# A change to a kernel

A Trainium2 kernel in raw Bass. Each change is traced through the code before it is run; then its result is given, and at the end why.

## The inputs

The reference program's inputs, by name, type and shape:

~~~text
x: float32 [3125, 256]
src: int32 [50000]
dst: int32 [50000]
edge_type_16: int32 [50000]
edge_weight1: float32 [50000, 1]
L0_gnn_w1: float32 [16, 128, 2, 2]
L0_gnn_loop_w1: float32 [256, 256]
L0_gnn_b1: float32 [256]
L0_gnn_w2: float32 [16, 128, 2, 2]
L0_gnn_loop_w2: float32 [256, 256]
L0_gnn_b2: float32 [256]
L0_ffn_Wr: float32 [256, 8]
L0_ffn_br: float32 [8]
L0_ffn_W1: float32 [8, 256, 256]
L0_ffn_b1: float32 [8, 256]
L0_ffn_g1: float32 [8, 256]
L0_ffn_be1: float32 [8, 256]
L0_ffn_m1: float32 [8, 256]
L0_ffn_v1: float32 [8, 256]
L0_ffn_W2: float32 [8, 256, 256]
L0_ffn_b2: float32 [8, 256]
L0_ffn_g2: float32 [8, 256]
L0_ffn_be2: float32 [8, 256]
L0_ffn_m2: float32 [8, 256]
L0_ffn_v2: float32 [8, 256]
L0_ffn_Wo: float32 [8, 256, 256]
L0_ffn_bo: float32 [8, 256]
L1_gnn_W1: float32 [256, 256]
L1_gnn_b1: float32 [256]
L1_gnn_W2: float32 [256, 256]
L1_gnn_att_src: float32 [256]
L1_gnn_att_dst: float32 [256]
L1_gnn_b2: float32 [256]
L1_ffn_Wr: float32 [256, 8]
L1_ffn_br: float32 [8]
L1_ffn_W1: float32 [8, 256, 512]
L1_ffn_b1: float32 [8, 512]
L1_ffn_W2: float32 [8, 512, 256]
L1_ffn_b2: float32 [8, 256]
L1_ffn_gamma: float32 [256]
L1_ffn_beta: float32 [256]
L2_gnn_W_self: float32 [256, 256]
L2_gnn_W_neigh: float32 [256, 256]
L2_ffn_Wg: float32 [256, 8]
L2_ffn_bg: float32 [8]
L2_ffn_W1: float32 [8, 256, 1024]
L2_ffn_b1: float32 [8, 1024]
L2_ffn_W2: float32 [8, 1024, 256]
L2_ffn_b2: float32 [8, 256]
L3_gnn_W1: float32 [256, 256]
L3_gnn_a1_src: float32 [4, 64]
L3_gnn_a1_dst: float32 [4, 64]
L3_gnn_b1: float32 [256]
L3_gnn_ln_g: float32 [256]
L3_gnn_ln_b: float32 [256]
L3_gnn_W2: float32 [256, 256]
L3_gnn_a2_src: float32 [1, 256]
L3_gnn_a2_dst: float32 [1, 256]
L3_gnn_b2: float32 [256]
L3_ffn_attention_mask: float32 [8, 1, 1, 256]
L3_ffn_wr: float32 [256, 1]
L3_ffn_br: float32 [1]
L3_ffn_w1: float32 [256, 1024]
L3_ffn_b1: float32 [1024]
L3_ffn_w2: float32 [1024, 256]
L3_ffn_b2: float32 [256]
~~~

## The kernel

This version passes the check below. Parts that the changes do not touch are left out, as marked.

~~~python
from contextlib import ExitStack
import numpy as np
import concourse.bass as bass
from concourse import mybir
ALU = mybir.AluOpType
ACT = mybir.ActivationFunctionType
AX = mybir.AxisListType.X
F32 = mybir.dt.float32
BF16 = mybir.dt.bfloat16
I32 = mybir.dt.int32
U32 = mybir.dt.uint32
F16 = mybir.dt.float16
U16 = mybir.dt.uint16
P = 128
# ... lines 15 to 17 left out
NPT = 125
NT = N // NPT
# ... lines 20 to 25 left out
KT = 440
NG = KT // G
RING = 5
UN = 5
GW = UN * NPT
# ... lines 31 to 35 left out
TB = 256
NB_X = 32
# ... lines 38 to 41 left out
        self.eng, self.sem, self.n = eng, sem, 0
# ... lines 43 to 55 left out
    for sem in sems:
# ... lines 57 to 61 left out
        self.eng, self.sem, self.i, self.per, self.n = eng, sem, i, per, 0
# ... lines 63 to 73 left out
class Phase:
    def __init__(self, nc, tag):
        self.nc, self.tag, self.ctx, self.sems = nc, tag, ExitStack(), []
# ... lines 77 to 85 left out
    def sb(self, name, shape, dt=F32):
        return self.ctx.enter_context(self.nc.sbuf_tensor(f"{self.tag}_{name}", shape, dt))
    def sem(self, name):
        self.sems.append(self.ctx.enter_context(self.nc.semaphore(f"{self.tag}_{name}")))
        return self.sems[-1]
    def by_rows(self, name, n):
        return [Net.ctx.enter_context(self.nc.semaphore(f"{self.tag}_{name}{h}")) for h in range(n)]
# ... lines 93 to 136 left out
def sort_edges(K, rec, addr):
    nc = K.nc
    with Phase(nc, "sort") as ph:
# ... lines 140 to 160 left out
        def _(sp):
# ... lines 162 to 169 left out
            slots = K.rec_dram[0:KT * P, :].rearrange("(p k) c -> p k c", p=P)
            sp.dma_start(slots, rec_sb[:, :, :]).then_inc(defaults, 16)
# ... lines 172 to 258 left out
def edge_rows(K):
    nc = K.nc
    with Phase(nc, "edge_rows") as ph:
# ... lines 262 to 282 left out
        def _(sp):
            slots = K.rec_dram[0:KT * P, :].rearrange("(p k) c -> p k c", p=P)
            sp.dma_start(rec_sb[:, :, :], slots).then_inc(loaded, 16)
# ... lines 286 to 288 left out
def relation_tables(K, tag, w_name, loop_name, pre, pre_steps, norm, scatter=None):
    nc = K.nc
    with Phase(nc, tag) as ph:
        loaded, prep, dchain = ph.sem("loaded"), ph.sem("prep"), ph.sem("dchain")
        s_pre, s_tr, s_xt, s_mm = ph.sem("pre"), ph.sem("tr"), ph.sem("xt"), ph.sem("mm")
# ... lines 294 to 299 left out
        bias = ph.sb("bias", [P, D])
# ... lines 301 to 312 left out
        def _(sp):
# ... lines 314 to 318 left out
            sp.dma_start(bias[:, :], K.inp["L0_gnn_b1"].partition_broadcast(P)).then_inc(loaded, 16)
# ... lines 320 to 334 left out
        def _(dve):
# ... lines 336 to 362 left out
            def rows(it, u):
# ... lines 364 to 366 left out
                pre(dve, turn, it * UN + u, u, xin[:, u, :], mv, bias).then_inc(s_pre, 1)
# ... lines 368 to 422 left out
        def _(pe):
# ... lines 424 to 433 left out
            with pe.Fori(0, NT // UN) as it:
                turn_rows(it, 0)
                for u in range(UN):
# ... lines 437 to 440 left out
                    for q in range(NQ - 1):
# ... lines 442 to 446 left out
                        pe.matmul(K.ps[:, banks[q % 4], :], xt[:, u, c, :],
                                  diag[:, c, rg * 4:rg * 4 + 4, :].rearrange("p r f -> p (r f)"),
                                  start=True, stop=True).then_inc(s_mm, 1)
                    for c in range(DC):
                        mm = pe.matmul(K.ps[:, 6, 0:D], xt[:, u, c, :], w_loop[:, c, :], start=c == 0, stop=c == DC - 1)
                    mm.then_inc(s_mm, 1)
def edge_sum_cells(K, tag, table, rows, weights, first, many):
# ... lines 454 to 457 left out
    with Phase(nc, tag) as ph:
        s_zeroed, s_hot, s_mm, s_free = (ph.sem(n) for n in ("zeroed", "hot", "mm", "free"))
        s_one, s_out, moved, stored = (ph.sem(n) for n in ("one", "out", "moved", "stored"))
# ... lines 461 to 479 left out
        def _(pool):
            pool.iota(columns_i, [[CW, CROWS], [1, CW]], base=0, channel_multiplier=0).then_inc(s_columned, 1)
            for g in range(NG):
                b = g % RING
                if g >= RING:
                    pool.wait_ge(s_mm, (g - RING + 1) * G + 1)
                for u in range(G):
                    k = g * G + u
                    pool.indirect_dma_start(rows_in[:, b, u, :], None, table,
                                            bass.IndirectOffsetOnAxis(rows[:, k:k + 1], 0)).then_inc(gathered[b], 16)
        @block.vector
        def _(dve):
# ... lines 492 to 500 left out
            for g in range(NG):
                b = g % RING
                if g >= RING:
                    dve.wait_ge(s_mm, (g - RING + 1) * G + 1)
# ... lines 505 to 513 left out
        def _(act):
# ... lines 515 to 521 left out
            for t in range(NT):
# ... lines 523 to 527 left out
                act.copy(K.acc[:, t, 0:D], sums(side)).then_inc(s_out, 1)
                for j in range(whole):
                    act.copy(stage[:, j * 4:j * 4 + 4, u, :], cells(side, j).rearrange("p (s n) -> p s n", n=NPT)).then_inc(s_out, 1)
                if rest:
                    act.copy(stage[:, whole * 4:many, u, :], others(side).rearrange("p (s n) -> p s n", n=NPT)).then_inc(s_out, 1)
                act.wait_ge(s_out, (t + 1) * outs)
# ... lines 534 to 539 left out
        def _(sp):
            for g in range(NT // UN):
                sp.wait_ge(s_out, (g + 1) * UN * outs)
# ... lines 543 to 546 left out
        def _(pe):
            pe.sem_inc(s_mm, 1)
            pe.sem_inc(s_free, 2)
            pe.wait_ge(s_zeroed, 2 * outs)
            for g in range(NG):
# ... lines 552 to 556 left out
                for q, tile in enumerate(tiles):
                    side = tile % 2
                    hold(pe, s_free, tile + 1)
                    for u in range(q * PAIR, q * PAIR + PAIR):
# ... lines 561 to 566 left out
                        pe.matmul(K.ps[:, bass.ds(side * 4 + 3, 1), 0:D].rearrange("p a n -> p (a n)"), hot[:, b, u, :], rows_in[:, b, u, :],
                                  start=False, stop=True, skip_group_check=True).then_inc(s_mm, 1)
def dense_sum(K, tag, rows, masks=False):
    nc = K.nc
    with Phase(nc, tag) as ph:
        s_wide, s_mm, s_out, s_bits, s_tr, s_flip = (ph.sem(n) for n in ("wide", "mm", "out", "bits", "tr", "flip"))
# ... lines 573 to 596 left out
        def _(act):
            act.sem_inc(s_mm, UN)
            with act.Fori(0, NT // UN) as g:
# ... lines 600 to 604 left out
                for u in range(UN):
                    hold(act, s_mm, (g + 1) * NT + UN)
                    act.copy(K.acc[0:NPT, g * UN + u, 0:D], K.ps[0:NPT, u, 0:D]).then_inc(s_out, 1)
# ... lines 608 to 638 left out
        def _(pe):
            pe.sem_inc(s_out, 1)
            pe.sem_inc(s_flip, 1)
            with pe.Fori(0, NT // UN) as g:
                for s in range(NT):
# ... lines 644 to 650 left out
                    mm.then_inc(s_mm, 1)
# ... lines 652 to 657 left out
def node_pass(K, tag, w_names, vectors, pre, norm=None, post=None, act_post=None, pool_post=None, keep_xt=False,
              keep_xn=False, gates=None, cols=0, scores=None, relu=False, early=None, ones_cols=None):
    nc = K.nc
    heads, src_name, dst_name = scores if scores is not None else (0, None, None)
# ... lines 662 to 665 left out
    with Phase(nc, tag) as ph:
        loaded, s_stats, s_aggr, s_var, s_rstd, s_inv = (ph.sem(n) for n in ("loaded", "stats", "aggr", "var", "rstd", "inv"))
        s_half, s_pre, s_tr, s_xt, s_mm = (ph.sem(n) for n in ("half", "pre", "tr", "xt", "mm"))
        s_post, s_apost, s_ppost, s_w, s_exp, s_sum = (ph.sem(n) for n in ("post", "apost", "ppost", "w", "exp", "sum"))
# ... lines 670 to 678 left out
        tools.logits, tools.marked, tools.top = (ph.sb(n, [P, NT, 8]) for n in ("logits", "marked", "top"))
# ... lines 680 to 714 left out
        def _(dve):
# ... lines 716 to 737 left out
            def weigh_vectors():
                dve.wait_ge(loaded, n_loads)
                f = D // heads
                for j, name in enumerate((src_name, dst_name)):
                    dve.tensor_tensor(prod[:, j, :, :], w_sb[:, :, 0:D], vec[name][:, :].unsqueeze(1).to_broadcast([P, DC, D]),
                                      ALU.mult).then_inc(s_w, 1)
                dve.wait_ge(s_w, 2)
                for j in range(2):
                    for c in range(DC):
                        dve.tensor_reduce(w_sb[:, c, D + j * heads:D + (j + 1) * heads],
                                          prod[:, j, c, :].rearrange("p (h f) -> p h f", h=heads), AX, ALU.add).then_inc(s_w, 1)
            def use(i):
                if gates is not None:
                    dve.wait_ge(s_mm, (i + 1) * UN)
# ... lines 752 to 775 left out
        def _(act):
# ... lines 777 to 782 left out
            for t in range(NT + LAG):
                if norm is not None and t % UN == 0 and 0 < t // UN < NT // UN - 1:
                    root(t // UN + 1)
                if t < NT:
                    act.wait_ge(s_tr, t + 1)
                    if products and not keep_xt and t >= XB:
                        act.wait_ge(s_mm, t - XB + 1)
                    source = ps_t(t).rearrange("p (c f) -> p c f", c=DC)
                    if relu:
                        act.activation(turned(t), source, ACT.Relu).then_inc(s_xt, 1)
                    else:
                        act.copy(turned(t), source).then_inc(s_xt, 1)
                if has_act and t >= LAG:
                    act.wait_ge(s_mm, t - LAG + 1)
# ... lines 797 to 810 left out
        def _(pe):
# ... lines 812 to 822 left out
            if scores is not None:
                pe.wait_ge(s_w, 2 + 2 * DC)
            for t in range(NT if products else 0):
# ... lines 826 to 833 left out
                mm.then_inc(s_mm, 1)
# ... lines 835 to 841 left out
class SoftmaxGates:
    exp = True
    def __init__(self, K, bias_name):
        self.K, self.bias_name = K, bias_name
# ... lines 846 to 851 left out
    def final(self, dve, link, ps, tools):
        logits, top = tools.logits[:, :, :], tools.top[:, :, 0]
        wide = [P, NT, 8]
        dve.tensor_tensor(logits, logits, top.unsqueeze(2).to_broadcast(wide), ALU.subtract).then_inc(tools.s_sum, 1)
# ... lines 856 to 859 left out
class TopTwoGates:
    exp = True
    def __init__(self, K, bias_name):
        self.K, self.bias_name = K, bias_name
    def batch(self, dve, link, i, ps, tools):
        tiles = range(i * UN, (i + 1) * UN)
        here = slice(i * UN, (i + 1) * UN)
# ... lines 867 to 873 left out
    def final(self, dve, link, ps, tools):
        logits, marked, top = tools.logits[:, :, :], tools.marked[:, :, :], tools.top[:, :, 0]
        wide = [P, NT, 8]
        dve.tensor_tensor(logits, logits, top.unsqueeze(2).to_broadcast(wide), ALU.subtract).then_inc(tools.s_sum, 1)
        dve.wait_ge(tools.s_exp, 1)
        link(dve.scalar_tensor_tensor(out=logits, in0=marked, scalar=-BIG, in1=logits, op0=ALU.is_equal, op1=ALU.mult))
# ... lines 880 to 885 left out
        self.K, self.bias_name = K, bias_name
# ... lines 887 to 891 left out
def dense_experts(K, tag):
# ... lines 893 to 896 left out
    with Phase(nc, tag) as ph:
        consts, prep, turned = ph.sem("consts"), ph.sem("prep"), ph.sem("turned")
        w_in = [ph.sem("w_in0"), ph.sem("w_in1")]
        s_one, s_h1, s_two, s_h2, s_out, s_add = (ph.sem(n) for n in ("one", "h1", "two", "h2", "out", "add"))
        s_bias, s_root = ph.sem("bias"), ph.sem("root")
# ... lines 902 to 911 left out
        B = {n: cst[:, i, :, :] for i, n in enumerate(order)}
# ... lines 913 to 917 left out
        def _(sp):
            for i, n in enumerate(order):
                rows = K.inp[f"L0_ffn_{n}"].rearrange("e (c p) -> (e c) p", p=P)
                dst = raw[i * ES:(i + 1) * ES, :] if i < 8 else raw2[(i - 8) * ES:(i - 7) * ES, :]
                sp.dma_start(dst, rows).then_inc(consts, 16)
            sp.dma_start(bo[:, :, :].rearrange("p e d -> p (e d)"),
                         K.inp["L0_ffn_bo"].rearrange("e d -> (e d)").partition_broadcast(P)).then_inc(consts, 16)
            with sp.Fori(0, NE // 2) as eo:
                for b in range(2):
                    ahead(sp, s_out, eo * (2 * NT) if b == 0 else eo * (2 * NT))
# ... lines 928 to 931 left out
        def _(dve):
# ... lines 933 to 947 left out
            with dve.Fori(0, NE) as e:
                with dve.Fori(0, NCH) as ch:
                    n = e * NT + ch * UN
                    for u in range(UN):
                        t = ch * UN + u
                        ahead(dve, s_out, n + u + 1)
# ... lines 954 to 957 left out
                        dve.scalar_tensor_tensor(out=K.x[:, t, :], in0=y[:, u % 2, :], scalar=K.gate[:, t, bass.ds(e, 1)],
                                                 in1=K.x[:, t, :], op0=ALU.mult, op1=ALU.add).then_inc(s_add, 1)
        @block.scalar
        def _(act):
# ... lines 962 to 966 left out
            with act.Fori(0, NE) as e:
                with act.Fori(0, NCH) as ch:
                    n = e * (NCH * 4) + ch * 4
                    for h in range(2):
                        for c in range(DC):
                            hold(act, s_one, n + h * 2 + c + 1)
                            ahead(act, s_two, n if h == 0 else n)
                            act.activation(h1[:, h, c, :], ps_one[h][c], ACT.Relu, bias=B["be1"][:, bass.ds(e, 1), c],
                                           scale=B["g1"][:, bass.ds(e, 1), c]).then_inc(s_h1, 1)
                    for h in range(2):
                        for c in range(DC):
                            ahead(act, s_two, n + h * 2 + c + 1)
                            ahead(act, s_out, e * NT + ch * UN)
                            act.activation(h2[:, c, h * HF:(h + 1) * HF], ps_two[h][c], ACT.Relu,
                                           bias=B["be2"][:, bass.ds(e, 1), c],
                                           scale=B["g2"][:, bass.ds(e, 1), c]).then_inc(s_h2, 1)
        @block.tensor
        def _(pe):
            start(pe, s_two, s_out)
# ... lines 986 to 989 left out
            with pe.Fori(0, NE // 2) as eo:
                for b in range(2):
                    hold(pe, w_in[b], (eo + 1) * 48)
                    with pe.Fori(0, NCH) as ch:
# ... lines 994 to 1012 left out
                        for u in range(UN):
# ... lines 1014 to 1019 left out
                            mm.then_inc(s_out, 1)
def heads_of(ap, heads):
    f = D // heads
    return ap[:, 0:heads * (f + 1)].rearrange("p (h f) -> p h f", h=heads)
def ones_of(K, heads):
    f = D // heads
    return K.acc[:, :, 0:heads * (f + 1)].rearrange("p t (h f) -> p t h f", h=heads)[:, :, :, f]
def attention_rows(K, heads):
    f = D // heads
    def act_post(act, t, ps, tools):
        return act.copy(heads_of(K.acc[:, t, :], heads)[:, :, 0:f], ps[:, 0:D].rearrange("p (h f) -> p h f", h=heads))
    return act_post
class AttentionInput:
    CELLS, MASKS = 3, 3
    def __init__(self, K, tag, scope):
        nc = K.nc
        self.K = K
        self.s_cell, self.s_mask = ([Net.ctx.enter_context(nc.semaphore(f"{tag}_{n}{b}")) for b in range(many)]
                                    for n, many in (("cell", self.CELLS), ("mask", self.MASKS)))
        self.cell = scope.enter_context(nc.sbuf_tensor(f"{tag}_cell", [P, self.CELLS, UN * GW + 1], U16))
        self.masks = scope.enter_context(nc.sbuf_tensor(f"{tag}_masks", [P, self.MASKS, N + 1], BF16))
# ... lines 1041 to 1043 left out
    def cell_in(self, sp, i):
        b, g, q = i % self.CELLS, i // UN % (NT // UN), i % UN
        sp.dma_start(self.cell[:, b, 0:UN * GW].rearrange("p (s n) -> p s n", n=GW),
# ... lines 1047 to 1052 left out
def dense_attention(K, tag, given, heads, loops, bias_name, relu=False, to_aux=False):
    nc = K.nc
    f, NG5 = D // heads, NT // UN
    NGR = heads * NG5
    NB, LOOKS = NGR * UN, heads * NT
    RB, CB3, MB = 4, given.CELLS, given.MASKS
    BAND = 4 * NPT
    W = f + 1
    across = W <= P
    MM, OUTS = (2, 2) if across else (UN, 2 * UN)
    def looks_by(b):
        return min(LOOKS, b + 8, 5 + 2 * (b + 1))
# ... lines 1065 to 1078 stand in the diff
        spare = K.aux[:, :, :].rearrange("p t d -> p (t d)")
        srow = [spare[:, h % 2 * N:(h % 2 + 1) * N] for h in range(heads)]
        sums = K.xt[:, :, :].rearrange("p c n -> p (c n)").rearrange("p (t d) -> p t d", d=D)
        block = ph.block()
        src, dst = [K.score_src[:, :, h] for h in range(heads)], [K.score_dst[:, :, h] for h in range(heads)]
        node_rows = [heads_of(K.acc[:, s, :], heads) for s in range(NT)]
        def five(a, g):
            return a[0:NPT, g * UN:(g + 1) * UN]
        def looped(b):
            g, q = b // UN % NG5, b % UN
            return q == g and g * UN < loops
        diags = [sum(looped(c) for c in range(b + 1)) for b in range(NB)]
        @block.sync
        def _(sp):
# ... lines 1093 to 1095 left out
            sp.dma_start(bias[:, :], K.inp[bias_name].partition_broadcast(P)).then_inc(s_bias, 16)
# ... lines 1097 to 1099 left out
            for b in range(CB3, NB + CB3):
                if b < NB:
                    sp.wait_ge(s_p, (b - CB3 + 1) * UN)
# ... lines 1103 to 1108 left out
        def _(dve):
            link = Chain(dve, step)
            def look(n):
# ... lines 1112 to 1115 left out
                dve.tensor_tensor_reduce(out=masks[0:NPT, n % MB, 0:N], in0=masks[0:NPT, n % MB, 0:N], in1=srow[h][0:NPT, :],
                                         scale=1.0, scalar=-BIG, op0=ALU.add, op1=ALU.max,
                                         accum_out=top[0:NPT, h, t:t + 1]).then_inc(s_max, 1)
            def shift(r):
                h, g = r // NG5, r % NG5
                t, m = five(top[:, h, :], g), five(low[:, h, :], g)
                dve.wait_ge(s_max, (r + 1) * UN)
                if g * UN < loops:
                    link(dve.tensor_tensor(t, t, five(src[h], g), ALU.max))
                link(dve.tensor_tensor(t, t, five(dst[h], g), ALU.add))
                link(dve.scalar_tensor_tensor(out=m, in0=t, scalar=0.2, in1=t, op0=ALU.mult, op1=ALU.max))
                if g * UN >= loops:
                    link(dve.scalar_tensor_tensor(out=m, in0=five(K.degree, g), scalar=0.0, in1=m, op0=ALU.is_gt, op1=ALU.mult))
                dve.scalar_tensor_tensor(out=m, in0=five(dst[h], g), scalar=0.2, in1=m, op0=ALU.mult,
# ... lines 1130 to 1144 stand in the diff
                        own = cell[0:NPT, b % CB3, u * (GW + NPT):u * (GW + NPT) + NPT]
                        ins = dve.tensor_tensor(own, own, K.ident[0:NPT, 0:NPT], ALU.add)
                    ins.then_inc(s_diag, 1)
            def weigh(b):
                parts = UN if b == 0 else 1
                dve.wait_ge(s_cell[b % CB3], (b // CB3 + 1) * 16)
                if looped(b):
                    dve.wait_ge(s_diag, diags[b])
                for i in range(parts):
                    n = UN // parts
                    dve.wait_ge(s_e, b * UN + (i + 1) * n)
                    here = ring[0:NPT, b % RB, i * n:(i + 1) * n, :].rearrange("p u n -> p (u n)")
                    dve.scalar_tensor_tensor(out=here, in0=here, scalar=1.0, in1=cell[0:NPT, b % CB3, i * n * GW:(i + 1) * n * GW],
                                             op0=ALU.min, op1=ALU.mult).then_inc(s_p, n)
            def finish(g):
                dve.wait_ge(s_out, ((heads - 1) * NG5 + g + 1) * OUTS)
# ... lines 1161 to 1164 left out
                link(dve.tensor_tensor(y.rearrange("p t (h f) -> p t h f", h=heads), y.rearrange("p t (h f) -> p t h f", h=heads),
                                       total[0:NPT, t, :].unsqueeze(3).to_broadcast([NPT, UN, heads, f]), ALU.mult))
                wide = bias[0:NPT, :].unsqueeze(1).to_broadcast([NPT, UN, D])
# ... lines 1168 to 1176 left out
            dve.tensor_scalar(dst8[0:NPT, :, 0:heads], K.score_dst[0:NPT, :, 0:heads], 0.8, None, ALU.mult).then_inc(s_parts, 1)
            dve.tensor_scalar(src8[0:NPT, :, 0:heads], K.score_src[0:NPT, :, 0:heads], 0.8, None, ALU.mult).then_inc(s_parts, 1)
            dve.tensor_scalar(src2[0:NPT, :, 0:heads], K.score_src[0:NPT, :, 0:heads], 0.2, None, ALU.mult).then_inc(s_parts, 1)
# ... lines 1180 to 1186 left out
            for b in range(NB):
                if b + 1 < NB:
# ... lines 1189 to 1196 left out
                if b % UN == 3 and b // UN > (heads - 1) * NG5:
                    dve.wait_ge(s_bias, 16)
                    finish(b // UN - (heads - 1) * NG5 - 1)
            finish(NG5 - 1)
        @block.scalar
        def _(act):
            def rows_out(r):
                act.wait_ge(s_wide, r + 1)
                if r >= 2:
                    act.wait_ge(s_w, (r - 1) * UN * UN)
                act.copy(rows[:, r % 2, :, 0:BAND], K.ps[:, 5:7, 0:BAND]).then_inc(s_rows, 1)
                act.copy(rows[:, r % 2, :, BAND:GW], K.ps[:, 7, 0:2 * NPT].rearrange("p (j n) -> p j n", j=2)).then_inc(s_rows, 1)
            def row_out(h, i, bank):
# ... lines 1210 to 1226 stand in the diff
                if across:
                    side = r % 2 * 2
                    if r > 0:
                        act.wait_ge(s_back, r)
                    act.copy(turned[0:W, 0:BAND], K.ps[0:W, side, 0:BAND]).then_inc(s_turned, 1)
                    act.wait_ge(s_mm, (r + 1) * NT * MM)
                    act.copy(turned[0:W, BAND:GW], K.ps[0:W, side + 1, 0:NPT]).then_inc(s_turned, 1)
                    return
                for u in range(UN):
                    act.wait_ge(s_mm, ((r + 1) * NT - 1) * UN + u + 1)
                    act.copy(sums[0:NPT, g * UN + u, h * f:(h + 1) * f], K.ps[0:NPT, u, 0:f]).then_inc(s_out, 1)
                    act.copy(total[0:NPT, g * UN + u, h:h + 1], K.ps[0:NPT, u, f:W]).then_inc(s_out, 1)
            def settle(r):
                h, g = r // NG5, r % NG5
                act.wait_ge(s_back, r + 1)
                back = K.ps[0:NPT, 4, 0:UN * W].rearrange("p (u w) -> p u w", w=W)
                act.copy(sums[0:NPT, g * UN:(g + 1) * UN, h * f:(h + 1) * f], back[:, :, 0:f]).then_inc(s_out, 1)
                act.copy(total[0:NPT, g * UN:(g + 1) * UN, h:h + 1], back[:, :, f:W]).then_inc(s_out, 1)
            act.activation(warm[:, :], K.ones[:, 0:1], ACT.Exp)
            for i in range(7):
# ... lines 1247 to 1259 stand in the diff
                    rows_out(r + 1)
# ... lines 1261 to 1268 stand in the diff
                    settle(r - 1)
            evict(NGR - 1)
            if across:
                settle(NGR - 1)
        @block.tensor
        def _(pe):
            def spread(r):
                h, g = r // NG5, r % NG5
                pe.wait_ge(s_top, r + 1)
                pe.wait_ge(s_rows, r * 2)
                for j, a in enumerate((dst8[:, :, h], low[:, h, :])):
                    for u in range(UN):
                        out = K.ps[:, 5 + j, u * NPT:(u + 1) * NPT] if u < 4 else K.ps[:, 7, j * NPT:(j + 1) * NPT]
                        mm = pe.matmul(out, a[0:NPT, g * UN + u:g * UN + u + 1].to_broadcast([NPT, P]), K.ident[0:NPT, 0:NPT],
                                       start=True, stop=True)
                mm.then_inc(s_wide, 1)
            def row(h, i, bank):
                for t in range(i * 4, min(i * 4 + 4, NT)):
                    mm = pe.matmul(K.ps[:, bank, t % 4 * NPT:(t % 4 + 1) * NPT], src[h][0:NPT, t:t + 1].to_broadcast([NPT, P]),
                                   K.ident[0:NPT, 0:NPT], start=True, stop=True)
                mm.then_inc(s_row, 1)
            def turn_back(r):
                pe.wait_ge(s_turned, (r + 1) * 2)
                if r > 0:
                    pe.wait_ge(s_out, r * OUTS)
# ... lines 1294 to 1299 left out
            pe.wait_ge(s_parts, 3)
            spread(0)
            for b in range(NB):
                r, q = b // UN, b % UN
                h, g = r // NG5, r % NG5
                for v in range(UN):
                    s = q * UN + v
                    pe.wait_ge(s_p, b * UN + (v + 1 if b == 0 else UN))
                    if across:
# ... lines 1309 to 1311 left out
                        pe.matmul(K.ps[0:W, side, 0:BAND], node_rows[s][0:NPT, h, :], ring[0:NPT, b % RB, v, 0:BAND],
                                  start=s == 0, stop=s == NT - 1).then_inc(s_mm, 1)
                        pe.matmul(K.ps[0:W, side + 1, 0:NPT], node_rows[s][0:NPT, h, :], ring[0:NPT, b % RB, v, BAND:GW],
                                  start=s == 0, stop=s == NT - 1).then_inc(s_mm, 1)
                        continue
                    for u in range(UN):
                        if s == 0 and r > 0:
                            pe.wait_ge(s_out, ((r - 1) * UN + u + 1) * 2)
                        pe.matmul(K.ps[0:NPT, u, 0:W], ring[0:NPT, b % RB, v, u * NPT:(u + 1) * NPT],
                                  node_rows[s][0:NPT, h, :], start=s == 0, stop=s == NT - 1).then_inc(s_mm, 1)
# ... lines 1322 to 1325 left out
                if q == 4 and g < 3 and h + 1 < heads:
                    pe.wait_ge(s_rows, (r + 2) * 2)
# ... lines 1328 to 1331 left out
def add_mean(K, tag):
    nc = K.nc
    with Phase(nc, tag) as ph:
# ... lines 1335 to 1338 left out
        def _(dve):
# ... lines 1340 to 1343 left out
            link(dve.tensor_tensor(sums, sums, weight[:, :].unsqueeze(2).to_broadcast([P, NT, D]), ALU.mult))
            dve.tensor_tensor(K.x[:, :, :], K.x[:, :, :], sums, ALU.add)
def degree_roots(K):
    nc = K.nc
    with Phase(K.nc, "dinv") as ph:
        a, b, loaded, s_wide, s_mm = (ph.sem(n) for n in ("a", "b", "loaded", "wide", "mm"))
        totals = ph.sb("totals", [NT, NT // UN, GW], U16)
        wide = ph.sb("wide", [NT, NT // UN, GW])
# ... lines 1352 to 1356 left out
        def _(pe):
# ... lines 1358 to 1361 left out
            mm.then_inc(s_mm, 1)
        @block.vector
        def _(dve):
            dve.wait_ge(loaded, 16)
            dve.tensor_copy(wide[:, :, :], totals[:, :, :]).then_inc(s_wide, 1)
            dve.wait_ge(s_mm, 1)
# ... lines 1368 to 1376 left out
def residual(K, tag, bias_name):
    nc = K.nc
    with Phase(nc, tag) as ph:
        loaded, step, cleared, x_loaded = ph.sem("loaded"), ph.sem("step"), ph.sem("cleared"), ph.sem("x_loaded")
        bias = ph.sb("bias", [P, D])
        block = ph.block()
        @block.sync
        def _(sp):
# ... lines 1385 to 1388 left out
            sp.dma_start(bias[:, :], K.inp[bias_name].partition_broadcast(P)).then_inc(loaded, 16)
        @block.vector
        def _(dve):
# ... lines 1392 to 1395 left out
            link(dve.tensor_tensor(K.aux[:, :, :], K.aux[:, :, :], bias[:, :].unsqueeze(1).to_broadcast([P, NT, D]), ALU.add))
            dve.wait_ge(x_loaded, 32)
            link(dve.tensor_tensor(K.x[:, :, :], K.x[:, :, :], K.aux[:, :, :], ALU.add))
def wide_experts(K, tag, turns, pairs, HC, act, load, target, beside=None):
# ... lines 1400 to 1403 left out
    with Phase(nc, tag) as ph:
        w_in = [ph.sem(f"w_in{b}") for b in range(pairs)]
        s_one, s_h, s_out, s_bias, s_add, s_index = (ph.sem(n) for n in ("one", "h", "out", "bias", "add", "index"))
# ... lines 1407 to 1423 left out
        def _(dve):
            start(dve, s_add, s_bias)
            with dve.Fori(0, turns) as eo:
                for b in range(pairs):
                    hold(dve, w_in[b], (eo + 1) * 64)
                    with dve.Fori(0, NCH) as ch:
                        n = (eo * pairs + b) * NT + ch * UN
                        if beside is not None:
                            turn = LoopChain(dve, bchain, ch, 2 * UN)
                            for u in range(UN):
                                beside(dve, turn, ch * UN + u)
                                ahead(dve, s_out, n + u + 1)
                                dve.tensor_tensor(target[:, ch * UN + u, :], ps_out[u % 2], b2[:, b, :], ALU.add).then_inc(s_bias, 1)
                            turn.end()
                        for u in range(UN if beside is None else 0):
                            t = ch * UN + u
                            ahead(dve, s_out, n + u + 1)
# ... lines 1441 to 1447 left out
        def _(sc):
            with sc.Fori(0, turns) as eo:
                for b in range(pairs):
                    hold(sc, w_in[b], (eo + 1) * 64)
                    with sc.Fori(0, NCH) as ch:
# ... lines 1453 to 1455 left out
                        for hc in range(HC):
                            for half in range(2):
                                hold(sc, s_one, n + hc * 2 + half + 1)
                                sc.activation(h[:, hc, half * HF:(half + 1) * HF], ps_one[(hc * 2 + half) % 4], act,
                                              bias=b1[:, b, hc:hc + 1]).then_inc(s_h, 1)
        @block.tensor
        def _(pe):
            start(pe, s_out)
            with pe.Fori(0, turns) as eo:
                for b in range(pairs):
                    hold(pe, w_in[b], (eo + 1) * 64)
                    with pe.Fori(0, NCH) as ch:
# ... lines 1468 to 1479 left out
                        for u in range(UN):
# ... lines 1481 to 1484 left out
                            mm.then_inc(s_out, 1)
def route_tokens(K, tag):
# ... lines 1487 to 1489 left out
    with Phase(nc, tag) as ph:
        step, counted, zeroed, scan = ph.sem("step"), ph.sem("counted"), ph.sem("zeroed"), ph.sem("scan")
        s_mask, s_slots, s_ring, filled, iota_done = (ph.sem(n) for n in ("mask", "slots", "ring", "filled", "iota_done"))
# ... lines 1493 to 1520 left out
        def _(dve):
# ... lines 1522 to 1525 left out
            dve.tensor_scalar(flat(mask), flat(K.gate), 0.0, real[:, 0:1], ALU.is_gt, ALU.mult).then_inc(s_mask, 1)
# ... lines 1527 to 1571 left out
        def _(pool):
            pool.iota(num_i[:, :], [[1, NB_X]], base=0, channel_multiplier=0).then_inc(iota_done, 1)
# ... lines 1574 to 1588 left out
def sorted_experts(K, tag, load, act, HC):
    nc = K.nc
    QT = TB // P
    with Phase(nc, tag) as ph:
        w_in, x_in = ([ph.sem(f"{n}{b}") for b in range(2)] for n in ("w_in", "x_in"))
        s_tr, s_xt, s_one, s_h, s_out, s_y, s_free = (ph.sem(n) for n in ("tr", "xt", "one", "h", "out", "y", "free"))
# ... lines 1595 to 1603 left out
        rows = K.sorted_x[0:NB_X * TB, :].rearrange("(n q p) d -> n p q d", q=QT, p=P)
        out_rows = K.sorted_y.rearrange("(n q p) d -> n p q d", q=QT, p=P)
        @block.sync
        def _(sp):
            with sp.Fori(0, NB_X // 2) as it:
                for b in range(2):
# ... lines 1610 to 1613 left out
                    sp.dma_start(xs[:, b, :, :], rows[bass.ds(n, 1)].rearrange("a p q d -> p (a q) d")).then_inc(x_in[b], 16)
# ... lines 1615 to 1619 left out
        def _(pe):
            pe.sem_inc(s_out, 2 * QT)
# ... lines 1622 to 1630 left out
            def products(it, b, last=False):
# ... lines 1632 to 1643 left out
                for q in range(QT):
# ... lines 1645 to 1648 left out
                    mm.then_inc(s_out, 1)
# ... lines 1650 to 1656 left out
        def _(sc):
            sc.sem_inc(s_h, 4)
            with sc.Fori(0, NB_X // 2) as it:
                for b in range(2):
# ... lines 1661 to 1663 left out
                    for hc in range(HC):
                        hold(sc, s_one, n * HC + hc + 1)
                        sc.activation(h[:, b, hc, :], ps_one[hc % 4], act, bias=b1[:, b, hc:hc + 1]).then_inc(s_h, 1)
# ... lines 1667 to 1698 left out
def combine_experts(K, tag):
    nc = K.nc
    PARTS = 5
    with Phase(nc, tag) as ph:
        s_ring, s_add, lchain = ph.sem("ring"), ph.sem("add"), ph.sem("lchain")
# ... lines 1704 to 1708 left out
        def _(pool):
            with pool.Fori(0, NT // PARTS) as it:
                for b in range(PARTS):
                    t = it * PARTS + b
                    hold(pool, s_add, t + 1)
                    pool.tensor_copy(ring_idx[:, b, :], K.slots[:, :, t]).then_inc(s_ring, 1)
# ... lines 1715 to 1790 left out
def add_normed(K, tag, gamma_name, beta_name):
    nc = K.nc
    with Phase(nc, tag) as ph:
# ... lines 1794 to 1807 left out
        def _(dve):
            dve.wait_ge(loaded, 32)
            with dve.Fori(0, NT // UN) as it:
# ... lines 1811 to 1815 left out
                rows = K.aux[:, bass.ds(it * UN, UN), :]
# ... lines 1817 to 1824 left out
def rank_rows(K, tag):
    nc = K.nc
    with Phase(nc, tag) as ph:
# ... lines 1828 to 1843 left out
        def _(dve):
# ... lines 1845 to 1847 left out
            dve.tensor_tensor(diag[:, :, :], eye, K.token_w[:, :].unsqueeze(2).to_broadcast(wide), ALU.mult).then_inc(s_diag, 1)
# ... lines 1849 to 1862 left out
def add_largest(K, tag, count):
    nc = K.nc
    with Phase(nc, tag) as ph:
        step = ph.sem("step")
        gate = ph.sb("gate", [P, NT])
# ... lines 1868 to 1877 left out
def add_normed(K, tag, gamma_name, beta_name):
    nc = K.nc
    with Phase(nc, tag) as ph:
# ... lines 1881 to 1894 left out
        def _(dve):
            dve.wait_ge(loaded, 32)
            with dve.Fori(0, NT // UN) as it:
# ... lines 1898 to 1902 left out
                rows = K.aux[:, bass.ds(it * UN, UN), :]
# ... lines 1904 to 1908 left out
                turn(dve.tensor_tensor(x_rows, x_rows, rows, ALU.add))
                turn.end()
            dve.tensor_tensor(K.x[:, :, :], K.x[:, :, :], beta[:, :].unsqueeze(1).to_broadcast([P, NT, D]), ALU.add)
def largest_gates(K, tag, count):
    nc = K.nc
    with Phase(nc, tag) as ph:
        step, lchain, s_row, s_copied, s_diag = (ph.sem(n) for n in ("step", "lchain", "row", "copied", "diag"))
        diag, rows = ph.sb("diag", [P, NT, NPT]), ph.sb("rows", [P, NT, NPT])
# ... lines 1917 to 1919 left out
        flat, flat_diag = rows[:, :, :].rearrange("p t n -> p (t n)"), diag[:, :, :].rearrange("p t n -> p (t n)")
# ... lines 1921 to 1932 left out
        def _(dve):
            link = Chain(dve, step)
            wide = [P, NT, NPT]
            eye = K.ident[:, 0:NPT].unsqueeze(1).to_broadcast(wide)
            dve.tensor_tensor(diag[:, :, :], eye, K.token_w[:, :].unsqueeze(2).to_broadcast(wide), ALU.mult).then_inc(s_diag, 1)
# ... lines 1938 to 1942 left out
            link(dve.tensor_tensor(diag[:, :, :], rows[:, :, :], eye, ALU.mult))
# ... lines 1944 to 1953 left out
            dve.scalar_tensor_tensor(out=K.gate[:, :, 0], in0=rank[:, :], scalar=float(count), in1=K.token_w[:, :],
                                     op0=ALU.is_lt, op1=ALU.mult)
def store(K, out):
    nc = K.nc
    with Phase(nc, "store") as ph:
# ... lines 1959 to 1961 left out
        def _(sp):
            rows = out.rearrange("(t p) d -> p t d", p=NPT)
            sp.dma_start(rows[0:112], K.x[0:112, :, :]).then_inc(stored, 16)
            sp.dma_start(rows[112:NPT], K.x[112:NPT, :, :]).then_inc(stored, 16)
            sp.wait_ge(stored, 32)
def relations(K, rel_rows, pre_hidden):
    spare = K.x[:, :, :].rearrange("p t d -> p (t d)")
    K.staged = spare.bitcast(U16)[:, 0:(NT - SPLIT) * GW]
    K.columns = spare.bitcast(F16)[:, 8200:8200 + CROWS * CPITCH].rearrange("p (r n) -> p r n", r=CROWS)
    K.src_part, K.cell = spare[:, 4920:4920 + KT], spare[:, 5360:5360 + KT]
# ... lines 1972 to 1975 left out
def build(nc, inp, out):
    K = Net()
    K.nc, K.inp = nc, inp
    ctx = ExitStack()
    with ctx:
        def sb(name, shape, dt=F32):
            return ctx.enter_context(nc.sbuf_tensor(name, shape, dt))
        Net.ctx = ctx
        Net.passed = {e.engine: ctx.enter_context(nc.semaphore(f"passed_{name}")) for name, e in (
            ("sp", nc.sync), ("act", nc.scalar), ("pe", nc.tensor), ("dve", nc.vector), ("pool", nc.gpsimd))}
        K.ps = ctx.enter_context(nc.psum_tensor("ps", [P, 8, 512], F32))
        K.x = sb("x_nodes", [P, NT, D])
        K.acc = sb("acc", [P, NT, TW])
        K.loop_out = K.aux = sb("aux", [P, NT, D])
        K.row_f, K.row_b = sb("row_f", [P, P]), sb("row_b", [P, P], BF16)
        K.col_f = sb("col_f", [P, 1])
        K.ident, K.ident_b = sb("ident", [P, P]), sb("ident_b", [P, P], BF16)
        K.before, K.ones = sb("before", [P, P]), sb("ones", [P, P])
        K.degree = sb("degree", [P, NT])
        K.cells = nc.dram_tensor("cells", [NT // UN, NT, P, GW], U16).ap()
        K.masks = nc.dram_tensor("masks", [NT, P, N], BF16).ap()
        K.rec_dram = nc.dram_tensor("rec_dram", [KT * P + EC, 4], F32).ap()
        K.rel_table = nc.dram_tensor("rel_table", [NPAD, R, D], F32).ap()
        K.dinv = sb("dinv", [P, NT])
        rel_rows = K.rel_table.rearrange("n r f -> (n r) f")
        setup(K)
        def pre_norm(dve, turn, t, u, xin, mv, bias):
            mean, root = (mv[:, bass.ds(t, 1), i] for i in range(2))
            return dve.tensor_scalar(xin, K.x[:, t, :], mean, root, ALU.subtract, ALU.mult)
        def pre_hidden(dve, turn, t, u, xin, mv, bias):
            turn(dve.tensor_tensor(xin, K.acc[:, t, 0:D], bias[:, :], ALU.add))
            turn(dve.tensor_tensor(xin, xin, K.loop_out[:, t, :], ALU.add))
            return dve.tensor_scalar(xin, xin, 0.0, None, ALU.max)
        with ExitStack() as edges:
            K.tile_of, K.rel_row = (edges.enter_context(nc.sbuf_tensor(n, [P, KT], I32)) for n in ("tile_of", "rel_row"))
            K.slot_dst, K.slot_w = (edges.enter_context(nc.sbuf_tensor(n, [P, KT], F32)) for n in ("slot_dst", "slot_w"))
            K.tile_end = edges.enter_context(nc.sbuf_tensor("tile_end", [P, NT], I32))
            with ExitStack() as scope:
                rec = scope.enter_context(nc.sbuf_tensor("rec", [P, EC, 4], F32))
                addr = scope.enter_context(nc.sbuf_tensor("addr", [P, EC], I32))
# ... lines 2016 to 2019 left out
        K.xt = sb("xt_nodes", [P, DC, NPAD])
        K.gate = sb("gate", [P, NT, 8])
# ... lines 2022 to 2024 left out
        K.score = sb("score", [P, NT, 8])
        K.score_src, K.score_dst = K.score[:, :, 0:4], K.score[:, :, 4:8]
        degree_roots(K)
        def scaled(dve, link, i, ps_y, s_mm, s_post, tools):
            for t in range(i * UN, (i + 1) * UN):
                dve.wait_ge(s_mm, t + 1)
# ... lines 2031 to 2039 left out
        with ExitStack() as scope:
# ... lines 2041 to 2045 left out
        K.pick = sb("pick", [P, 2], I32)
        node_pass(K, "prep1", [], [], normed(K), norm=lambda t: K.x[:, t, :], keep_xt=True, keep_xn=True)
        route_two(K, "route1")
        def load_picked(sp, eo, b, w1, w2, b1, b2, sem):
# ... lines 2050 to 2054 left out
            sp.dma_start(b2, K.inp["L1_ffn_b2"][one, :].to_broadcast([P, D])).then_inc(sem, 16)
        wide_experts(K, "ffn1", 1, 2, 4, ACT.Gelu, load_picked, K.aux)
        add_normed(K, "res1b", "L1_ffn_gamma", "L1_ffn_beta")
        def max_k(dve, link, i, ps_y, s_mm, s_post, tools):
# ... lines 2059 to 2071 left out
                                         op0=ALU.is_equal, op1=ALU.mult).then_inc(s_post, 1)
        def own_rows(act, t, ps, tools):
            if t >= UN:
                act.wait_ge(tools.s_ppost, t - UN + 1)
            return act.copy(tools.own[:, t % UN, :], ps[:, D:2 * D])
        def add_own(pool, t, tools):
            return pool.tensor_tensor(K.x[:, t, :], K.x[:, t, :], tools.own[:, t % UN, :], ALU.add)
        node_pass(K, "sage", ["L2_gnn_W_neigh", "L2_gnn_W_self"], [], normed(K), norm=lambda t: K.x[:, t, :],
# ... lines 2080 to 2087 stand in the diff
            one = bass.ds(e, 1)
            sp.dma_start(w1, K.inp["L2_ffn_W1"][one, :, :].rearrange("a (c p) n -> p (a c) n", p=P)).then_inc(sem, 16)
            sp.dma_start(w2, K.inp["L2_ffn_W2"][one, :, :].rearrange("a (c p) n -> p (a c) n", p=P)).then_inc(sem, 16)
            sp.dma_start(b1, K.inp["L2_ffn_b1"][one, :].rearrange("a (c p) -> p (a c)", p=P)).then_inc(sem, 16)
            sp.dma_start(b2, K.inp["L2_ffn_b2"][one, :].to_broadcast([P, D])).then_inc(sem, 16)
        node_pass(K, "prep2", ["L2_ffn_Wg"], [("L2_ffn_bg", 8)], normed(K), norm=lambda t: K.x[:, t, :],
                  keep_xn=True, gates=TopTwoGates(K, "L2_ffn_bg"), cols=8)
# ... lines 2095 to 2100 stand in the diff
            node_pass(K, "gat2", ["L3_gnn_W1"], [("L3_gnn_a1_src", D), ("L3_gnn_a1_dst", D)], normed(K),
                      norm=lambda t: K.x[:, t, :], act_post=attention_rows(K, 4), scores=(4, "L3_gnn_a1_src", "L3_gnn_a1_dst"),
                      early=given.first, ones_cols=ones_of(K, 4))
            dense_attention(K, "att2", given, 4, LOOPED, "L3_gnn_b1", to_aux=True)
        def mid_norm(dve, i, tiles, row, tools):
            for t in tiles:
                dve.scalar_tensor_tensor(out=row(t), in0=K.aux[:, t, :], scalar=tools.mv[:, t, 0:1], in1=tools.vec["L3_gnn_ln_g"][:, :],
# ... lines 2108 to 2111 left out
        with ExitStack() as scope:
# ... lines 2113 to 2117 left out
        K.token_w = sb("token_w", [P, NT])
# ... lines 2119 to 2125 left out
        with ExitStack() as scope:
            def scoped(name, shape, dt=F32):
                return scope.enter_context(nc.sbuf_tensor(name, shape, dt))
# ... lines 2129 to 2135 left out
def kernel(**inputs):
# ... lines 2137 to 2142 left out
    for name, value in inputs.items():
# ... lines 2144 to 2147 left out
        inp[name] = nc.dram_tensor(f"in_{name}", list(a.shape), _mybir.dt.from_np(a.dtype), kind="ExternalInput").ap()
# ... lines 2149 to 2152 left out
~~~

## The check

Each version is built for the chip and then run in the instruction-level simulator with its race detector on. The run must end, and the outputs must be finite and agree with the reference within bounds. A version can fail by a data race, a semaphore race, a deadlock, NaN or inf, wrong values, a read of memory that it has not written, or a refusal by the build. The simulator fills memory that was never written with NaN and refuses most reads of bytes that still belong to an earlier tile.

## Change 1, to the kernel above

~~~diff
--- before.py
+++ after.py
@@ -1065,14 +1065,15 @@
     with Phase(nc, tag) as ph:
         s_cell, s_mask, cell, masks = given.s_cell, given.s_mask, given.cell, given.masks
         s_row, s_rowed, s_max, s_top, s_wide, s_rows = (ph.sem(n) for n in ("row", "rowed", "max", "top", "wide", "rows"))
-        s_z, s_w, s_e, s_p, s_mm, s_out = (ph.sem(n) for n in ("z", "w", "e", "p", "mm", "out"))
+        s_w, s_e, s_p, s_mm, s_out = (ph.sem(n) for n in ("w", "e", "p", "mm", "out"))
         s_diag, step, s_bias = ph.sem("diag"), ph.sem("step"), ph.sem("bias")
         ring = ph.sb("ring", [P, RB, UN, GW])
         warm = ph.sb("warm", [P, 1])
         if across:
             s_turned, s_back, turned = ph.sem("turned"), ph.sem("back"), ph.sb("turned", [P, GW])
-        rows = ph.sb("rows", [P, 2, 2, GW])
-        top, low = ph.sb("top", [P, heads, NT]), ph.sb("low", [P, heads, NT])
+        rows, both = ph.sb("rows", [P, 2, 2, GW]), ph.sb("both", [P, GW])
+        idle = K.gate[:, :, :].rearrange("p t e -> p (t e)")
+        top, low = (idle[:, j * 4 * NT:(j * 4 + heads) * NT].rearrange("p (h t) -> p h t", h=heads) for j in range(2))
         src8, src2, dst8 = (ph.sb(n, [P, NT, 4]) for n in ("src8", "src2", "dst8"))
         s_parts = ph.sem("parts")
         bias, total = ph.sb("bias", [P, D]), ph.sb("total", [P, NT, heads])
@@ -1130,15 +1131,17 @@
                                          op1=ALU.subtract).then_inc(s_top, 1)
             def lower(b):
                 r = b // UN
-                parts = UN if b == 0 else 1
+                h = r // NG5
                 if b % UN == 0:
                     dve.wait_ge(s_rows, (r + 1) * 2)
-                for i in range(parts):
-                    n = UN // parts
-                    dve.wait_ge(s_z, b * UN + (i + 1) * n)
-                    here = ring[0:NPT, b % RB, i * n:(i + 1) * n, :]
-                    dve.tensor_tensor(here, here, rows[0:NPT, r % 2, 1, :].unsqueeze(1).to_broadcast([NPT, n, GW]),
-                                      ALU.add).then_inc(s_w, n)
+                    dve.wait_ge(s_parts, 3)
+                    link(dve.tensor_tensor(both[0:NPT, :], rows[0:NPT, r % 2, 0, :], rows[0:NPT, r % 2, 1, :], ALU.add))
+                for u in range(UN):
+                    if b >= RB:
+                        dve.wait_ge(s_mm, ((b - RB) * UN + u + 1) * MM)
+                    t = b % UN * UN + u
+                    dve.scalar_tensor_tensor(out=ring[0:NPT, b % RB, u, :], in0=both[0:NPT, :], scalar=src8[0:NPT, t, h:h + 1],
+                                             in1=rows[0:NPT, r % 2, 1, :], op0=ALU.add, op1=ALU.max).then_inc(s_w, 1)
                 if looped(b):
                     dve.wait_ge(s_cell[b % CB3], (b // CB3 + 1) * 16)
                     for u in range(UN):
@@ -1210,17 +1213,6 @@
                 tiles = min(4, NT - i * 4)
                 act.wait_ge(s_row, h * 7 + i + 1)
                 act.copy(srow[h][:, i * BAND:i * BAND + tiles * NPT], K.ps[:, bank, 0:tiles * NPT]).then_inc(s_rowed, 1)
-            def bend(b):
-                r = b // UN
-                h = r // NG5
-                if b % UN == 0:
-                    act.wait_ge(s_rows, (r + 1) * 2)
-                for u in range(UN):
-                    s = b % UN * UN + u
-                    if b >= RB:
-                        act.wait_ge(s_mm, ((b - RB) * UN + u + 1) * MM)
-                    act.activation(ring[0:NPT, b % RB, u, :], rows[0:NPT, r % 2, 0, :], ACT.Relu,
-                                   bias=src8[0:NPT, s, h:h + 1]).then_inc(s_z, 1)
             def evict(r):
                 h, g = r // NG5, r % NG5
                 act.wait_ge(s_mm, (r + 1) * NT * MM - (MM - 1))
@@ -1247,13 +1239,11 @@
                 row_out(0, i, i)
             act.wait_ge(s_parts, 3)
             rows_out(0)
-            bend(0)
-            bend(1)
             for b in range(NB):
                 r, q = b // UN, b % UN
                 h, g = r // NG5, r % NG5
                 for u in range(UN):
-                    act.wait_ge(s_w, b * UN + (u + 1 if b == 0 else UN))
+                    act.wait_ge(s_w, b * UN + u + 1)
                     here = ring[0:NPT, b % RB, u, :]
                     act.activation(here, here, ACT.Exp, bias=src2[0:NPT, q * UN + u, h:h + 1]).then_inc(s_e, 1)
                 if q == 3 and r + 1 < NGR:
@@ -1261,8 +1251,6 @@
                 if q == 1 and g in (1, 2, 3) and h + 1 < heads:
                     for j in range(3 if g < 3 else 1):
                         row_out(h + 1, (g - 1) * 3 + j, 5 + j)
-                if b + 2 < NB:
-                    bend(b + 2)
                 if q == RB - 3 and r > 0:
                     evict(r - 1)
                 if across and q == RB - 2 and r > 0:
@@ -2080,8 +2068,9 @@
                   post=max_k, act_post=own_rows, pool_post=add_own)
         dense_sum(K, "sum4", K.aux)
         add_mean(K, "res2")
-        K.slots, K.slot_gate = sb("slots", [P, 2, NT], I32), sb("slot_gate", [P, 2, NT])
-        K.block_expert = sb("block_expert", [P, NB_X], I32)
+        routed = ExitStack()
+        K.slots, K.slot_gate = (routed.enter_context(nc.sbuf_tensor(n, [P, 2, NT], dt)) for n, dt in (("slots", I32), ("slot_gate", F32)))
+        K.block_expert = routed.enter_context(nc.sbuf_tensor("block_expert", [P, NB_X], I32))
         K.sorted_x = nc.dram_tensor("sorted_x", [NB_X * TB + 2 * NPAD, D], F32).ap()
         K.sorted_y = nc.dram_tensor("sorted_y", [NB_X * TB, D], F32).ap()
         def load_expert(sp, e, w1, w2, b1, b2, sem):
@@ -2095,6 +2084,7 @@
         route_tokens(K, "route2")
         sorted_experts(K, "ffn2", load_expert, ACT.Gelu, 8)
         combine_experts(K, "join2")
+        routed.close()
         LOOPED = 1250 // NPT
         with ExitStack() as scope:
             given = AttentionInput(K, "att2", scope)
~~~

### Trace

1. Hunks in order.
 - Names: `s_z` goes. `both` [P, GW] F32 is new. `top` and `low` become views of `K.gate`.
 - DVE `lower`: it builds `both`, then makes five `scalar_tensor_tensor` writes into `ring` and increments `s_w` by 1 each. It waits on `s_mm`, `s_parts` and `s_rows`.
 - ACT: `bend` is deleted.
 - ACT loop: `bend(0)` and `bend(1)` go, and the `s_w` wait becomes `b * UN + u + 1`.
 - ACT loop: `bend(b + 2)` goes.
 - `build`: `slots`, `slot_gate` and `block_expert` move to the `routed` stack.
 - `build`: `routed.close()` follows "join2".

2. Is the algebra the same? The old value is Relu(rows0 + src8) + rows1. The new value is max((rows0 + rows1) + src8, rows1). Taking rows1 out of both arms gives max(rows0 + src8, 0) + rows1, which is equal. The scalar index is `t = b % UN * UN + u`, matching the old `s`, and `h = r // NG5` is unchanged. Only fp32 rounding differs.

3. Operand rules. `out`, `in0` and `in1` are F32 in SBUF, start at partition 0 and have [125, 625] elements. The scalar is a [125, 1] pointer. The Trainium skill's Vector page accepts such a [P, 1] operand and asks that two SBUF inputs start in one quadrant, which holds. No PSUM operand is involved.

4. RAW on DVE. The Vector page says that its DRAIN does not make a same-engine read-after-write safe. Is `both` read too early? It is written under `link(...)`, the form used in `shift`, where the following instruction reads `t` or `m`. The body of `Chain` is left out, but that use needs a wait inside it. `src8` comes from this engine with `s_parts`; `dve.wait_ge(s_parts, 3)` at b = 0 covers it, and all later trips.

5. WAR on `both`. At b = 5 it is rewritten while the readers from `lower(4)` are earlier DVE instructions. `lower(b+1)` appears to run ahead of `weigh(b)`, so no semaphore need report `lower(4)` finished. VectorE is a strict FIFO, and the Trainium skill gives the next op as not starting until the pipe empties unless it overlaps by not being held. Either way a later write follows the earlier streaming read of the same partition addresses at equal positions, so no reader sees new data.

6. `ring` slots, RB = 4.
 - b = 0..3 write fresh slots.
 - b = 4, u = 0 waits for `s_mm` >= 1*MM, so PE has read slot 0, v = 0. u = 4 waits for 5*MM.
 - In the middle, b = 52, u = 2 waits for (48*5+3)*MM.
 - For four heads, NB = 100 and the last trip, b = 99, u = 4, waits for 480*MM.
 PE had waited on `s_p` for that slot, so the Exp and the multiply there were over. ACT's removed `s_mm` wait is inherited through `s_w`.

7. `s_w` counts. Each b still adds 5 in total. ACT's Exp at (b, u) waits for b*5+u+1, exactly after its own write. Increments come from one in-order engine. `rows_out(r)` for r >= 2 waits for (r-1)*25, which is every `lower` of r-2. That r's read of rows0 and rows1 for `both` precedes these increments, so the slot r % 2 is free. ACT no longer reads `rows`, so its removed `s_rows` wait protects nothing else.

8. Can the new DVE wait close a cycle? Old `lower(b+1)` waited for `s_z`, whose producer waited for the same `s_mm` of b-3, so the PE dependency is old.
 - Trip b = 8: `lower(9)` needs PE's block 5. Without `across`, PE block 5 needs `evict(0)`, which ACT makes after Exp of block 6, which needs `lower(6)`, issued in trip 5. All lie earlier.
 - With `across`, `settle(0)` follows Exp of block 7, which needs only `lower(7)`. The place of `turn_back` is left out, but ACT formerly did more before `settle`, so no wait was added there.
 - `lower(5)` needs `s_rows` >= 4, from `rows_out(1)` after Exp of block 3. `lower(3)` precedes that.
 - The end: `lower(NB-1)` needs block NB-5. In the loop, `finish` still waits for outputs that ACT makes one or two blocks earlier; the last `finish` waits for those of `evict(NGR - 1)` or `settle(NGR - 1)`, after ACT's last block.

9. `K.gate` views. The flat width is 8*NT = 200. `top` takes 0..heads*25 and `low` takes 100..100+heads*25, so they are disjoint at heads = 4 and heads = 1. Is `K.gate` live? It was written for prep2 and used by route2. `combine_experts` has `slot_gate` for weights. gat2 has no `gates` argument. Reads of `top` follow `accum_out` and `s_max`. Reads of `low` on PE follow `s_top`. Nothing is read before its write under the new name. PE takes only rows 0:NPT.

10. Closing `routed`. Between its opening and `routed.close()` only DRAM tensors and phase-scoped tensors are made, so stack order holds. The bytes may go to `AttentionInput`, whose early DMAs start in "gat2", a later phase than "join2". Phase exit code is left out. Printed code has no later use of `K.slots`; lines 2119 to 2135 are partly hidden.

11. Space in att2, in bytes per partition, with NT = 25 and D = 256.
 - x, aux and xt come to 76800, and acc is at least 26000.
 - `ring` is 50000 and `rows` 10000; cell and masks are 37512.
 - `both` and `turned` are 5000. `bias`, `total` and the three parts are 2624.
 - Row, identity, before and ones tensors are 2560. gate, score, degree, dinv and small ones are about 1820.
 The total is near 212300, against about 212,800. Growth is 2500 - 800 - 528 = 1172. About 500 bytes remain for hidden tensors, a wider `TW` or padding. The sum cannot be closed from printed lines, and it shows no overflow.

12. Weighing. No printed line shows a race, a cycle or a stale read. The riskiest new access is DVE overwriting `ring`, closed by `dve.wait_ge(s_mm, ((b - RB) * UN + u + 1) * MM)`. The remaining risk is space at the build, followed by a hidden use of the released tensors. The forecast is a pass.

Verdict before the run: it passes the check (chance of passing: 82 in 100).

### Result

The version failed with a data race.

~~~text
RaceCondition: Single-core race (core 0)
WRITE(att1_both) without proper synchronization with prior op READ(att1_both) which is DVE instruction #4323, but this WRITE is only synchronized with DVE instructions through #4318.
Prior Instruction I-41638 : DVE TensorScalarPtr wait:S[att1_mm]>=25 out=[dt.float32@att1_ring_set+2500:[[12500, 125], [1, 625]]] in=[dt.float32@att1_both_set:[[625, 125], [1, 625]], dt.float32@att1_src8_set+96:[[100, 125], [1, 1]], dt.float32@att1_rows_set+625:[[2500, 125], [1, 625]]] op0=AluOpType.add reverse0=False op1=AluOpType.max reverse1=False apply_transpose=False is_tensor_scalar_addr=False is_scalar_tensor_tensor=True is_tensor_tensor_scan=False negate_second_output=False  update:S[att1_w]++1
Current Instruction I-41646 : DVE TensorTensor wait:S[att1_parts]>=3 out=[dt.float32@att1_both_set:[[625, 125], [1, 625]]] in=[dt.float32@att1_rows_set+1250:[[2500, 125], [1, 625]], dt.float32@att1_rows_set+1875:[[2500, 125], [1, 625]]] op=AluOpType.add  update:S[att1_step]++1
~~~

## Trying a fix

The message says the write of `both`, a TensorTensor reading `rows` at +1250 and +1875 (r = 1, b = 5), is ordered only after DVE instruction #4318, while `both` is read by #4323. That read writes `ring` at +2500 (slot 0, u = 4) with `src8` at +96 (t = 24): `lower(4)`, u = 4. Step 5 saw this pair and wrongly let queue order settle it. The added `link(dve.tensor_tensor(both...` keeps one buffer for every r, and its waits on `s_rows` and `s_parts` count none of the preceding reads. A repair must make the rewrite wait for them. Each read adds one to `s_w`, five per block, so `b * UN` counts all earlier ones: 25 at b = 5. A second `both` would cost 2500 bytes. Other printed rewrites by `lower`, those of `ring`, have the `s_mm` wait.

~~~diff
--- before.py
+++ after.py
@@ -1136,4 +1136,5 @@
                     dve.wait_ge(s_rows, (r + 1) * 2)
                     dve.wait_ge(s_parts, 3)
+                    dve.wait_ge(s_w, b * UN)
                     link(dve.tensor_tensor(both[0:NPT, :], rows[0:NPT, r % 2, 0, :], rows[0:NPT, r % 2, 1, :], ALU.add))
                 for u in range(UN):
~~~

At b = 5 the wait for 25 passes only when #4323 has finished, and later groups follow the same count. The 25 increments come from earlier DVE instructions, so no cycle is added; at b = 0 the wait is for zero, a form `spread(0)` already uses. No memory is added, and the run had already passed the build. The remaining risk is a fault in "att2" or in the released tensors, which this race hid. A pass is likely. Chance of passing: 88 in 100.

The patched version passed the check.

The pass confirms that the wait for `b * UN` orders the rewrite of `both`, and with it that the later phases hold under the check; the patched version was not run on a chip. The added wait closes the reported pair. Its count rests on `lower` being called once for each `b`, in order, in lines left out; the message and the pass agree with that. "count none of the preceding reads" is false: `s_rows` follows Exps that waited for `s_w` up to 20. `lower` also rewrites `own`, after `s_cell`.

## Why change 1 failed

The deciding rule comes from the message: queue order on the DVE does not count as synchronization, for a write after a read too. Before the change there was no `both`; `rows` was rewritten by ACT after a wait on `s_w`. The Trainium skill calls VectorE's queue strict FIFO and measures stale same-engine reads after writes; whether this write after a read would do harm on a chip is unclear (not run).

The trace in hindsight. Step 5 went wrong. It found the exact pair, noting that "no semaphore need report `lower(4)` finished", then closed it on "VectorE is a strict FIFO". That is issue order; the checker asks for a completion wait. The claim that "no reader sees new data" rested on assumed streaming positions across two instructions.

A count over printed lines points to it. `act.wait_ge(s_w, b * UN + u + 1)` reaches 20 for block 3, `rows_out(1)` follows, and the last increment of `lower(4)` is 25. The calls of `lower` and `weigh` are left out: the wait of `weigh(4)` for `s_e` at 25 would cover these reads if it came before `lower(5)`, and the message shows that it does not. Step 4 had already demanded a completion wait for the read-after-write on the same buffer. Step 7 likewise used `s_w` to free `rows` for ACT, yet did not ask for it on `both`. Step 12 carried the error on: its "No printed line shows a race" is false, and it named the overwrite of `ring` as the riskiest new access where the rewrite of `both` was the unguarded one.

Step 9 weighed the liveness of `K.gate` only around att2. The failing phase is att1, where the same views replace `top` and `low`; the step checked that they are disjoint at heads = 1, but not whether `K.gate` is live there. The patched version passed with those views in place, so this gap did no harm in the check. The space that step 11 could not close did not stop the build either.

To carry over. When a DVE instruction rewrites a buffer that earlier DVE instructions have read, check that a wait or an explicit drain before the rewrite covers the last read, directly or through another engine's count. Under this checker, order on the DVE queue alone is not enough.
